# A change to a kernel

A Trainium2 kernel in raw Bass. Each change is traced through the code before it is run; then its result is given, and at the end why.

## The reference

~~~python
import numpy as np
import jax
import jax.numpy as jnp
def _softmax(x, axis=-1):
    return jax.nn.softmax(x, axis=axis)
def _gelu(x):
    return jax.nn.gelu(x, approximate=True)
def _silu(x):
    return jax.nn.silu(x)
def _sigmoid(x):
    return jax.nn.sigmoid(x)
def _layernorm(x, axis=-1, eps=1e-05):
    m = jnp.mean(x, axis=axis, keepdims=True)
    v = jnp.var(x, axis=axis, keepdims=True)
    return (x - m) / jnp.sqrt(v + eps)
def _scatter_add(tgt, idx, src, axis=0):
    return tgt.at[idx].add(src)
def _segment_sum(src, seg, n):
    return jax.ops.segment_sum(src, seg, n)
kernel_name = 'mk_rec_standalone_d1_rec_r8_6adf0b'
def setup_inputs(seed: int=0):
    np.random.seed(seed)
    _w = jnp.asarray
    def _rec_inputs():
        import jax
        import jax.numpy as jnp
        _rk = jax.random.key(seed)
        r_x = -0.000611745 + 1.00059 * jax.random.normal(jax.random.fold_in(_rk, 1), (512, 39, 64), jnp.float32)
        return r_x
    r_x = _rec_inputs()
    def _L0_rec_setup():
        import jax, jax.numpy as jnp
        import numpy as np
        B, M, D = (1024, 39, 64)
        H1, H2 = (128, 128)
        def _cin_forward(x, Ws):
            x0 = x
            h = x
            outs = []
            for W in Ws:
                h = jnp.einsum('bid,bjd,ijh->bhd', x0, h, W)
                outs.append(h)
            out = jnp.concatenate(outs, axis=1)
            return out.sum(axis=-1)
        key = jax.random.key(seed)
        kx, k0, k1 = jax.random.split(key, 3)
        x = jax.random.normal(kx, (B, M, D), dtype=jnp.float32)
        W0 = jax.random.uniform(k0, (M, M, H1), minval=-0.05, maxval=0.05, dtype=jnp.float32)
        W1 = jax.random.uniform(k1, (M, H1, H2), minval=-0.05, maxval=0.05, dtype=jnp.float32)
        return {'x': x, 'W0': W0, 'W1': W1}
    _L0_rec_all = _L0_rec_setup()
    _L0_rec_in = {k: v for k, v in _L0_rec_all.items() if k in ('W0', 'W1')}
    del _L0_rec_all
    return {'r_x': r_x, 'L0_rec_W0': _L0_rec_in['W0'], 'L0_rec_W1': _L0_rec_in['W1']}
def reference(r_x, L0_rec_W0, L0_rec_W1):
    import jax
    import jax.numpy as jnp
    def _L0_rec_ref(x, W0, W1):
        import jax, jax.numpy as jnp
        import numpy as np
        B, M, D = (1024, 39, 64)
        H1, H2 = (128, 128)
        def _cin_forward(x, Ws):
            x0 = x
            h = x
            outs = []
            for W in Ws:
                h = jnp.einsum('bid,bjd,ijh->bhd', x0, h, W)
                outs.append(h)
            out = jnp.concatenate(outs, axis=1)
            return out.sum(axis=-1)
        return _cin_forward(x, (W0, W1))
    y = _L0_rec_ref(r_x, L0_rec_W0, L0_rec_W1)
    return y
_drawn_inputs = setup_inputs
def setup_inputs(seed=0):
    import zlib
    import numpy as np
    out = dict(_drawn_inputs(seed))
    spreads = {}
    factors = {}
    for name, (base, spread) in spreads.items():
        noise = np.random.default_rng([zlib.crc32(name.encode()), seed]).standard_normal(out[name].shape)
        drawn = base * np.exp(spread * noise) if base else spread * noise
        out[name] = jnp.asarray(drawn.astype(out[name].dtype))
    for name, factor in factors.items():
        out[name] = (out[name] * factor).astype(out[name].dtype)
    return out
~~~

## The kernel

This version passes the check below.

~~~python
from contextlib import ExitStack
import concourse.bass as bass
from concourse import mybir
F32 = mybir.dt.float32
ALU = mybir.AluOpType
FIELDS = 39
ONE = 39
HALF = 20
QUARTER = 10
EIGHTH = 5
W_ROWS = 110
X_ROWS = 100
TRI0 = 20
RECT0 = 60
PART = 64
W_FIRST = 60
X_FIRST = 50
W_SPAN = PART + W_ROWS - W_FIRST
X_SPAN = PART + X_ROWS - X_FIRST
RECT_AT = PART
def w_pairs(half):
    base = half * HALF
    rows = [(base + f, base + f) for f in range(HALF)]
    rows += [(base + EIGHTH * e + j, base + EIGHTH * e + k) for e in range(4) for k in range(1, EIGHTH) for j in range(k)]
    rows += [(base + QUARTER * q + a, base + QUARTER * q + EIGHTH + c)
             for q in range(2) for a in range(EIGHTH) for c in range(EIGHTH)]
    assert len(rows) == W_ROWS
    return rows
def x_pairs(half):
    base = half * HALF
    return [(base + a, base + QUARTER + c) for a in range(QUARTER) for c in range(QUARTER)]
def place(row, first):
    return row if row < first else PART + row - first
def cin_kernel(nc: bass.Bass, x_dense: bass.AP, x_single: bass.AP, w0_square: bass.AP, w0_rows: bass.AP,
               w1: bass.AP, c1_one: bass.AP, c1_first: bass.AP, c1_second: bass.AP, out: bass.AP):
    P, ALL_PAIRS, SLOTS = x_dense.shape
    HID = w1.shape[2]
    PAIRS = 64
    HALF_PAIRS = PAIRS // 2
    BATCHES = ALL_PAIRS // PAIRS
    B = 2 * PAIRS
    BANK = 512
    RING = 7
    PROD = HALF_PAIRS * W_ROWS
    PRODS = 3
    TILES = 4
    WORDS = 53120
    assert SLOTS == 40 and B == P == HID == 128
    ctx = ExitStack()
    with ctx:
        def sem(name):
            return ctx.enter_context(nc.semaphore(name))
        arena = ctx.enter_context(nc.sbuf_tensor("arena", [P, WORDS], F32))
        used = [0]
        def take(words):
            at = used[0]
            used[0] += words
            assert used[0] <= WORDS
            return at
        def view(start, *dims, rows=(0, P)):
            ap = [[WORDS, rows[1] - rows[0]]] + [[step, count] for step, count in dims]
            return bass.AP(arena, rows[0] * WORDS + start, ap)
        c_w0 = [take(SLOTS * HID)]
        c_xa0 = take(HALF * HID)
        c_w0.append(take(SLOTS * HID))
        c_xb0 = take(HALF * 2 * HID)
        s_w0 = take(SLOTS * B)
        s_x0 = take(21 * B)
        prod0 = [take(PROD) for _ in range(PRODS)]
        single0 = take(2 * PAIRS * SLOTS)
        dense0 = [take(HALF_PAIRS * SLOTS) for _ in range(4)]
        ident0 = take(HID)
        out_sb0 = take(2 * HID)
        one_c0 = take(TILES * HID)
        w1_0 = take(FIELDS * HID)
        w0_row0 = take(2 * (W_SPAN + X_SPAN))
        PAIR_SPAN = W_SPAN + X_SPAN
        OTHERS = [FIELDS - HALF, HALF]
        Y_WIDTH = [HALF * n + QUARTER * QUARTER for n in OTHERS]
        w0_raw0 = dense0[0]
        w0_row_raw0 = w0_raw0 + SLOTS * SLOTS
        assert w0_row_raw0 + 4 * PAIR_SPAN <= dense0[2]
        w0_sym0 = c_xa0
        y0 = [c_w0[1], prod0[0]]
        assert y0[0] + HALF * Y_WIDTH[0] <= s_w0 and y0[1] + HALF * Y_WIDTH[1] <= single0
        z_other0 = [s_w0, c_w0[1]]
        z_own0 = [s_w0 + OTHERS[0] * PAIR_SPAN, dense0[2]]
        one_second0 = z_own0[0] + HALF * W_SPAN
        assert one_second0 + TILES * HID <= prod0[0] and z_own0[1] + HALF * W_SPAN <= ident0
        assert z_other0[1] + OTHERS[1] * PAIR_SPAN <= c_xb0
        c1_second0 = prod0[2]
        banks = [ctx.enter_context(nc.psum_tensor(f"stage{i}", [P, BANK], F32)) for i in range(RING)]
        out_ps = ctx.enter_context(nc.psum_tensor("out_ps", [P, BANK], F32))
        ident_zeroed = sem("ident_zeroed")
        ident_ready = sem("ident_ready")
        single_zeroed = sem("single_zeroed")
        z_zeroed = sem("z_zeroed")
        w0_loaded = sem("w0_loaded")
        w0_ready = sem("w0_ready")
        w1_loaded = [sem(f"w1_loaded{i}") for i in range(3)]
        one_loaded = sem("one_loaded")
        one_ready = sem("one_ready")
        c1_first_loaded = sem("c1_first_loaded")
        c1_second_loaded = sem("c1_second_loaded")
        c1_ready = sem("c1_ready")
        z_ready = sem("z_ready")
        filled = sem("filled")
        emptied = sem("emptied")
        dense_loaded = [sem(f"dense_loaded{i}") for i in range(4)]
        single_loaded = [sem(f"single_loaded{i}") for i in range(2)]
        prod_ready = sem("prod_ready")
        batch_done = sem("batch_done")
        out_copied = sem("out_copied")
        out_stored = sem("out_stored")
        W1_PIECES = [(0, 10), (10, 20), (20, FIELDS)]
        PASSES = BATCHES * TILES
        UNITS = 2 * PASSES
        ROWS = [W_ROWS, X_ROWS, W_ROWS, X_ROWS + 9]
        FIRST_PART = [W_FIRST, X_FIRST, W_FIRST, X_FIRST]
        SPAN = [PART + r - f for r, f in zip(ROWS, FIRST_PART)]
        FIRST = [0, 20, 0, 0]
        COUNT = [SLOTS, 20, SLOTS, 21]
        GROUP = [6, 12, 6, 12]
        def groups(tile):
            return [(t, min(GROUP[tile], PAIRS - t)) for t in range(0, PAIRS, GROUP[tile])]
        def in_fours(kind, n):
            return [(kind, i, min(4, n - i)) for i in range(0, n, 4)]
        def weight_banks(half):
            own = FIELDS - OTHERS[half]
            return in_fours("x", OTHERS[half]) + in_fours("other", OTHERS[half]) + in_fours("own", own)
        def first_field(half, kind):
            return HALF * (half if kind == "own" else 1 - half)
        def slot_of(field):
            return field if field < HALF else field + 1
        SETUP_BANKS = FIELDS + sum(len(weight_banks(h)) for h in range(2))
        def banks_through(p):
            counts = [len(groups(t)) for t in range(TILES)]
            return SETUP_BANKS + (p + 1) // TILES * sum(counts) + sum(counts[:(p + 1) % TILES])
        def banks_through_unit(u):
            p, hf = divmod(u, 2)
            if hf:
                return banks_through(p)
            return banks_through(p - 1) + (HALF_PAIRS - 1) // GROUP[p % TILES] + 1
        block = ctx.enter_context(nc.Block())
        @block.gpsimd
        def _(pool):
            ident = view(ident0, (1, HID))
            nc.gpsimd.memset(ident, 0.0).then_inc(ident_zeroed, 1)
            pool.wait_ge(ident_zeroed, 1)
            nc.gpsimd.affine_select(out=ident, in_=ident, compare_op=ALU.not_equal, fill=1.0, base=0,
                                    pattern=[[-1, HID]], channel_multiplier=1).then_inc(ident_ready, 1)
            def zero_between(h):
                for at, rows in ((W_FIRST, PART - W_FIRST), (W_SPAN + X_FIRST, PART - X_FIRST)):
                    nc.gpsimd.memset(view(z_other0[h] + at, (PAIR_SPAN, OTHERS[h]), (1, rows)), 0.0)\
                        .then_inc(z_zeroed, 1)
            for h in range(2):
                nc.gpsimd.memset(view(z_own0[h], (1, HALF * W_SPAN)), 0.0).then_inc(z_zeroed, 1)
            zero_between(0)
            nc.gpsimd.memset(view(y0[1] + (HALF - 1) * Y_WIDTH[1], (1, Y_WIDTH[1])), 0.0).then_inc(z_zeroed, 1)
            nc.gpsimd.memset(view(single0, (1, 2 * PAIRS * SLOTS)), 0.0).then_inc(single_zeroed, 1)
            pool.wait_ge(z_ready, 1)
            zero_between(1)
        @block.sync
        def _(sp):
            def load_dense(n, hf):
                slot = 2 * (n % 2) + hf
                t0 = n * PAIRS + hf * HALF_PAIRS
                sp.dma_start(view(dense0[slot], (SLOTS, HALF_PAIRS), (1, SLOTS)), x_dense[:, t0:t0 + HALF_PAIRS, :])\
                    .then_inc(dense_loaded[slot], 16)
            def load_single(n, hf):
                t0 = n * PAIRS + hf * HALF_PAIRS
                for s in range(2):
                    rows = (s * P // 2, (s + 1) * P // 2)
                    sp.dma_start(view(single0 + (s * PAIRS + hf * HALF_PAIRS) * SLOTS, (SLOTS, HALF_PAIRS), (1, SLOTS),
                                      rows=rows), x_single[rows[0]:rows[1], t0:t0 + HALF_PAIRS, :])\
                        .then_inc(single_loaded[hf], 16)
            sp.dma_start(view(w0_raw0, (1, SLOTS * SLOTS)), w0_square).then_inc(w0_loaded, 16)
            sp.dma_start(view(w0_row_raw0, (1, 4 * PAIR_SPAN)), w0_rows).then_inc(w0_loaded, 16)
            for i, (f0, f1) in enumerate(W1_PIECES):
                sp.dma_start(view(w1_0 + f0 * HID, (HID, f1 - f0), (1, HID)), w1[:, f0:f1, :])\
                    .then_inc(w1_loaded[i], 16)
            sp.dma_start(view(one_c0, (HID, TILES), (1, HID)), c1_one[0]).then_inc(one_loaded, 16)
            sp.dma_start(view(one_second0, (HID, TILES), (1, HID)), c1_one[1]).then_inc(one_loaded, 16)
            sp.wait_ge(w0_ready, 2)
            for hf in range(2):
                load_dense(0, hf)
            sp.wait_ge(single_zeroed, 1)
            for hf in range(2):
                load_single(0, hf)
            sp.wait_ge(z_ready, 1)
            sp.dma_start(view(c_xb0, (2 * HID, HALF), (1, 2 * HID)), c1_first).then_inc(c1_first_loaded, 16)
            sp.wait_ge(z_ready, 2)
            sp.dma_start(view(c1_second0, (HID, HALF), (1, HID)), c1_second).then_inc(c1_second_loaded, 16)
            for n in range(1, BATCHES):
                for hf in range(2):
                    if n == 1:
                        sp.wait_ge(filled, banks_through_unit(0))
                    else:
                        sp.wait_ge(prod_ready, (n - 1) * 2 * TILES)
                    load_dense(n, hf)
                for hf in range(2):
                    sp.wait_ge(filled, banks_through_unit((n * TILES - 1) * 2 + hf))
                    load_single(n, hf)
        @block.vector
        def _(dve):
            dve.wait_ge(w0_loaded, 32)
            nc.vector.tensor_tensor(view(w0_sym0, (SLOTS, SLOTS), (1, SLOTS)), view(w0_raw0, (SLOTS, SLOTS), (1, SLOTS)),
                                    view(w0_raw0, (1, SLOTS), (SLOTS, SLOTS)), ALU.add).then_inc(w0_ready, 1)
            nc.vector.tensor_tensor(view(w0_row0, (1, 2 * PAIR_SPAN)), view(w0_row_raw0, (1, 2 * PAIR_SPAN)),
                                    view(w0_row_raw0 + 2 * PAIR_SPAN, (1, 2 * PAIR_SPAN)), ALU.add).then_inc(w0_ready, 1)
            dve.wait_ge(one_loaded, 32)
            one_c = view(one_c0, (1, TILES * HID))
            nc.vector.tensor_tensor(one_c, one_c, view(one_second0, (1, TILES * HID)), ALU.add).then_inc(one_ready, 1)
            def mixed_weights(half):
                n, width, y, zf, zn = OTHERS[half], Y_WIDTH[half], y0[half], z_other0[half], z_own0[half]
                near = y + HALF * n
                add = nc.vector.tensor_tensor
                for part in range(2):
                    f = EIGHTH * part
                    add(view(zf + W_SPAN + PART * part, (QUARTER, EIGHTH), (1, QUARTER), (PAIR_SPAN, n)),
                        view(y + f * width + QUARTER * n, (width, EIGHTH), (n, QUARTER), (1, n)),
                        view(y + QUARTER * width + f * n, (n, EIGHTH), (width, QUARTER), (1, n)), ALU.add)
                for q in range(2):
                    row, f = RECT_AT + q * EIGHTH * EIGHTH, QUARTER * q
                    add(view(zf + row, (EIGHTH, EIGHTH), (1, EIGHTH), (PAIR_SPAN, n)),
                        view(y + f * width + (f + EIGHTH) * n, (width, EIGHTH), (n, EIGHTH), (1, n)),
                        view(y + (f + EIGHTH) * width + f * n, (n, EIGHTH), (width, EIGHTH), (1, n)), ALU.add)
                    add(view(zn + (1 - q) * QUARTER * W_SPAN + row, (EIGHTH, EIGHTH), (1, EIGHTH), (W_SPAN, QUARTER)),
                        view(near + f * width + EIGHTH * QUARTER, (width, EIGHTH), (QUARTER, EIGHTH), (1, QUARTER)),
                        view(near + (f + EIGHTH) * width, (QUARTER, EIGHTH), (width, EIGHTH), (1, QUARTER)), ALU.add)
                for k in range(1, EIGHTH):
                    row = TRI0 + k * (k - 1) // 2
                    step = EIGHTH * (width + n)
                    add(view(zf + row, (10, 4), (1, k), (PAIR_SPAN, n)),
                        view(y + k * width, (step, 4), (n, k), (1, n)),
                        view(y + k * n, (step, 4), (width, k), (1, n)), ALU.add)
                    step = EIGHTH * (width + QUARTER)
                    for q in range(2):
                        f = QUARTER * q
                        add(view(zn + (1 - q) * QUARTER * W_SPAN + row + 20 * q, (10, 2), (1, k), (W_SPAN, QUARTER)),
                            view(near + (f + k) * width, (step, 2), (QUARTER, k), (1, QUARTER)),
                            view(near + f * width + k * QUARTER, (step, 2), (width, k), (1, QUARTER)), ALU.add)
                for q in range(2):
                    nc.vector.tensor_copy(
                        view(zn + (1 - q) * QUARTER * W_SPAN + QUARTER * q, (1, QUARTER), (W_SPAN, QUARTER)),
                        view(near + QUARTER * q * width, (width + QUARTER, QUARTER), (1, QUARTER)))
                nc.vector.tensor_copy(view(zf, (1, HALF), (PAIR_SPAN, n)), view(y, (width + n, HALF), (1, n)))\
                    .then_inc(z_ready, 1)
            def products(u):
                tile, hf = u // 2 % TILES, u % 2
                slot = 2 * (u // (2 * TILES) % 2) + hf
                if u // 2 % TILES == 0:
                    dve.wait_ge(dense_loaded[slot], 16 * (u // (4 * TILES) + 1))
                if u >= PRODS:
                    dve.wait_ge(filled, banks_through_unit(u - PRODS))
                x, to = dense0[slot] + HALF * (tile // 2), prod0[u % PRODS]
                T = (SLOTS, HALF_PAIRS)
                TO = (W_ROWS, HALF_PAIRS)
                mult = nc.vector.tensor_tensor
                if tile % 2:
                    if tile == 3:
                        nc.vector.tensor_copy(view(to + X_ROWS, TO, (1, 9)), view(x + QUARTER, T, (1, 9)))
                    mult(view(to, TO, (QUARTER, QUARTER), (1, QUARTER)), view(x, T, (1, QUARTER), (0, QUARTER)),
                         view(x + QUARTER, T, (0, QUARTER), (1, QUARTER)), ALU.mult).then_inc(prod_ready, 1)
                    return
                mult(view(to, TO, (1, HALF)), view(x, T, (1, HALF)), view(x, T, (1, HALF)), ALU.mult)
                for k in range(1, EIGHTH):
                    mult(view(to + TRI0 + k * (k - 1) // 2, TO, (10, 4), (1, k)), view(x, T, (EIGHTH, 4), (1, k)),
                         view(x + k, T, (EIGHTH, 4), (0, k)), ALU.mult)
                for q in range(2):
                    done = mult(view(to + RECT0 + q * EIGHTH * EIGHTH, TO, (EIGHTH, EIGHTH), (1, EIGHTH)),
                                view(x + QUARTER * q, T, (1, EIGHTH), (0, EIGHTH)),
                                view(x + QUARTER * q + EIGHTH, T, (0, EIGHTH), (1, EIGHTH)), ALU.mult)
                done.then_inc(prod_ready, 1)
            dve.wait_ge(z_zeroed, 5)
            dve.wait_ge(emptied, HALF)
            mixed_weights(0)
            dve.wait_ge(emptied, FIELDS)
            dve.wait_ge(z_ready, 1)
            mixed_weights(1)
            dve.wait_ge(z_ready, 2)
            for u in range(UNITS):
                if u == 2:
                    dve.wait_ge(c1_first_loaded, 16)
                    dve.wait_ge(c1_second_loaded, 16)
                    c1 = view(c_xb0, (2 * HID, HALF), (1, HID))
                    nc.vector.tensor_tensor(c1, c1, view(c1_second0, (HID, HALF), (1, HID)), ALU.add).then_inc(c1_ready, 1)
                    dve.wait_ge(c1_ready, 1)
                products(u)
        @block.scalar
        def _(act):
            g = 0
            for f in range(FIELDS):
                half = f // HALF
                width = Y_WIDTH[half]
                if f == HALF:
                    act.wait_ge(z_zeroed, 5)
                act.wait_ge(filled, g + 1)
                nc.scalar.copy(view(y0[half] + (f - half * HALF) * width, (1, width)), banks[g % RING][:, 0:width])\
                    .then_inc(emptied, 1)
                g += 1
            for half in range(2):
                for kind, i, n in weight_banks(half):
                    act.wait_ge(filled, g + 1)
                    rows = X_SPAN if kind == "x" else W_SPAN
                    field = first_field(half, kind) + i
                    if kind != "x":
                        to, step = c_w0[half] + slot_of(field) * HID, HID
                    elif half == 0:
                        to, step = c_xa0 + (1 + i) * HID, HID
                    else:
                        to, step = c_xb0 + 2 * HID * i + HID, 2 * HID
                        if i == 0:
                            act.wait_ge(c1_first_loaded, 16)
                    nc.scalar.copy(view(to, (step, n), (1, HID), rows=(0, rows)),
                                   banks[g % RING][0:rows, 0:n * HID].rearrange("p (s h) -> p s h", h=HID))\
                        .then_inc(emptied, 1)
                    g += 1
            def take_out(n):
                act.wait_ge(batch_done, n + 1)
                if n >= 1:
                    act.wait_ge(out_stored, 16 * n)
                nc.scalar.copy(view(out_sb0, (1, 2 * HID)), out_ps[:, 0:2 * HID]).then_inc(out_copied, 1)
                act.wait_ge(out_copied, n + 1)
                act.dma_start(out[n * B:(n + 1) * B, :], view(out_sb0, (1, 2 * HID))).then_inc(out_stored, 16)
            for p in range(PASSES):
                n, tile = divmod(p, TILES)
                rows, count = SPAN[tile], COUNT[tile]
                for t, some in groups(tile):
                    act.wait_ge(filled, g + 1)
                    nc.scalar.copy(view((s_x0 if tile % 2 else s_w0) + 2 * t, (B, count), (1, 2 * some), rows=(0, rows)),
                                   banks[g % RING][0:rows, 0:count * 2 * some].rearrange("p (s b) -> p s b", b=2 * some))\
                        .then_inc(emptied, 1)
                    g += 1
                if tile == 0 and n >= 1:
                    take_out(n - 1)
            take_out(BATCHES - 1)
            act.wait_ge(out_stored, 16 * BATCHES)
        @block.tensor
        def _(pe):
            def claim(g):
                if g >= RING:
                    pe.wait_ge(emptied, g - RING + 1)
                return banks[g % RING]
            g = 0
            pe.wait_ge(w0_ready, 2)
            for f in range(FIELDS):
                for i, (f0, _) in enumerate(W1_PIECES):
                    if f == f0:
                        pe.wait_ge(w1_loaded[i], 16)
                half = f // HALF
                n, base = OTHERS[half], HALF * half
                q = (f - base) // QUARTER
                bank = claim(g)
                w = view(w1_0 + f * HID, (1, HID))
                nc.tensor.matmul(bank[:, 0:HALF * n].rearrange("p (g i) -> p g i", i=n), w,
                                 view(w0_sym0 + base * SLOTS + HALF * (1 - half), (SLOTS, HALF), (1, n)),
                                 start=True, stop=True)
                nc.tensor.matmul(bank[:, HALF * n:Y_WIDTH[half]].rearrange("p (g i) -> p g i", i=QUARTER), w,
                                 view(w0_sym0 + (base + QUARTER * q) * SLOTS + base + QUARTER * (1 - q),
                                      (SLOTS, QUARTER), (1, QUARTER)), start=True, stop=True).then_inc(filled, 1)
                g += 1
            pe.wait_ge(ident_ready, 1)
            for half in range(2):
                pe.wait_ge(z_ready, half + 1)
                if half == 1:
                    pe.wait_ge(z_zeroed, 7)
                for kind, i0, n in weight_banks(half):
                    bank = claim(g)
                    rows = X_SPAN if kind == "x" else W_SPAN
                    first = W_SPAN if kind == "x" else 0
                    for m in range(n):
                        i = i0 + m
                        z = z_own0[half] + i * W_SPAN if kind == "own" else z_other0[half] + i * PAIR_SPAN + first
                        to = bank[0:rows, m * HID:(m + 1) * HID]
                        nc.tensor.matmul(to, view(w0_row0 + half * PAIR_SPAN + first, (1, rows)),
                                         view(w1_0 + (first_field(half, kind) + i) * HID, (1, HID)), start=True, stop=False)
                        done = nc.tensor.matmul(to, view(z, (1, rows)), view(ident0, (1, HID)), start=False, stop=True)
                    done.then_inc(filled, 1)
                    g += 1
            def sum_pair(p, t, g):
                tile = p % TILES
                rows, count, first = ROWS[tile], COUNT[tile], FIRST[tile]
                hf, in_unit = divmod(t, HALF_PAIRS)
                t0 = t // GROUP[tile] * GROUP[tile]
                some = min(GROUP[tile], PAIRS - t0)
                bank = claim(g) if t == t0 else banks[g % RING]
                if in_unit == 0:
                    if tile == 0:
                        pe.wait_ge(single_loaded[hf], 32 * (p // TILES + 1))
                    pe.wait_ge(prod_ready, 2 * p + hf + 1)
                for part, (r0, r1) in enumerate([(0, FIRST_PART[tile]), (FIRST_PART[tile], rows)]):
                    done = nc.tensor.matmul(
                        bank[PART * part:PART * part + r1 - r0, 0:count * 2 * some]
                        .rearrange("p (i b) -> p b i", b=2 * some)[:, 2 * (t - t0):2 * (t - t0) + 2, :],
                        view(prod0[(2 * p + hf) % PRODS] + in_unit * W_ROWS + r0, (1, r1 - r0)),
                        view(single0 + t * SLOTS + first, (PAIRS * SLOTS, 2), (1, count)), start=True, stop=True)
                if t < t0 + some - 1:
                    return g
                done.then_inc(filled, 1)
                return g + 1
            def weigh(p, s):
                n, tile = divmod(p, TILES)
                rows = SPAN[tile]
                if s == 0:
                    pe.wait_ge(emptied, banks_through(p))
                    if tile == 0:
                        if n == 0:
                            pe.wait_ge(one_ready, 1)
                        else:
                            pe.wait_ge(out_copied, n)
                    if p == 3:
                        pe.wait_ge(c1_ready, 1)
                    if p < TILES:
                        pe.wait_ge(emptied, SETUP_BANKS)
                sums = view((s_x0 if tile % 2 else s_w0) + s * B, (1, B), rows=(0, rows))
                if s == (0 if tile == 1 else 20):
                    w, to = view(one_c0 + tile * HID, (1, HID), rows=(0, rows)), out_ps[:, 0:HID]
                elif tile == 3:
                    w, to = view(c_xb0 + 2 * HID * s, (1, 2 * HID), rows=(0, rows)), out_ps[:, 0:2 * HID]
                else:
                    c0 = c_xa0 if tile == 1 else c_w0[tile // 2]
                    w, to = view(c0 + s * HID, (1, HID), rows=(0, rows)), out_ps[:, HID:2 * HID]
                last = tile == TILES - 1 and s == COUNT[tile] - 1
                done = nc.tensor.matmul(to, sums, w, start=tile == 0 and s == 0, stop=last, skip_group_check=True)
                if last:
                    done.then_inc(batch_done, 1)
            for p in range(PASSES):
                for t in range(PAIRS):
                    g = sum_pair(p, t, g)
                if p >= 1:
                    for s in range(COUNT[(p - 1) % TILES]):
                        weigh(p - 1, s)
            for s in range(COUNT[TILES - 1]):
                weigh(PASSES - 1, s)
def kernel(r_x, L0_rec_W0, L0_rec_W1):
    import numpy as _np
    import concourse.bacc as _bacc
    from concourse import mybir as _mybir
    from concourse.bass_utils import run_bass_kernel_spmd as _run
    x, w0, w1 = (_np.asarray(a) for a in (r_x, L0_rec_W0, L0_rec_W1))
    batch, fields, dim = x.shape
    hid = w0.shape[2]
    f32 = _np.float32
    by_row = x.reshape(batch // 2, 2, fields, dim).transpose(1, 3, 0, 2).reshape(2 * dim, batch // 2, fields)
    ones = _np.ones((2 * dim, batch // 2, 1), f32)
    square = _np.zeros((hid, 40, 40), f32)
    square[:, :fields, :fields] = w0.transpose(2, 0, 1)
    rows, one = _np.zeros((2, hid, 2, W_SPAN + X_SPAN), f32), _np.zeros((2, 128, 4, hid), f32)
    for half in range(2):
        for r, (f, g) in enumerate(w_pairs(half) + x_pairs(half)):
            if f == ONE or g == ONE:
                continue
            is_x = r >= W_ROWS
            row = place(r - W_ROWS, X_FIRST) if is_x else place(r, W_FIRST)
            tile, r = 2 * half + is_x, row + W_SPAN * is_x
            rows[0, :, half, r] = one[0, row, tile] = w0[f, g]
            if f != g:
                rows[1, :, half, r] = one[1, row, tile] = w0[g, f]
    c1_first, c1_second = _np.zeros((128, HALF, 2 * hid), f32), _np.zeros((128, HALF, hid), f32)
    for r, f in [(r, f) for r, (f, g) in enumerate(x_pairs(1)) if g == ONE] + [(X_ROWS + m, 30 + m) for m in range(9)]:
        c1_first[place(r, X_FIRST), :, :hid] = w0[f, :HALF]
        c1_second[place(r, X_FIRST)] = w0[:HALF, f]
    laid_out = (("x_dense", _np.concatenate([by_row, ones], 2)),
                ("x_single", _np.concatenate([by_row[:, :, :HALF], ones, by_row[:, :, HALF:]], 2)),
                ("w0_square", square.reshape(hid, -1)), ("w0_rows", rows.transpose(1, 0, 2, 3).reshape(hid, -1)),
                ("w1", w1.transpose(1, 0, 2)), ("c1_one", one), ("c1_first", c1_first), ("c1_second", c1_second))
    nc = _bacc.Bacc("TRN2", target_bir_lowering=False, num_devices=1)
    arrays, args = {}, []
    for name, a in laid_out:
        a = _np.ascontiguousarray(a)
        arrays[f"in_{name}"] = a
        args.append(nc.dram_tensor(f"in_{name}", a.shape, _mybir.dt.from_np(a.dtype), kind="ExternalInput").ap())
    out_shape = (batch, w0.shape[2] + w1.shape[2])
    args.append(nc.dram_tensor("out", out_shape, _mybir.dt.float32, kind="ExternalOutput").ap())
    cin_kernel(nc, *args)
    r = _run(nc, [arrays], core_ids=[0])
    return r.results[0]["out"]
~~~

## The check

Each version is built for the chip and then run in the instruction-level simulator with its race detector on. The run must end, and the outputs must be finite and agree with the reference within bounds. A version can fail by a data race, a semaphore race, a deadlock, NaN or inf, wrong values, a read of memory that it has not written, or a refusal by the build. The simulator fills memory that was never written with NaN and refuses most reads of bytes that still belong to an earlier tile.

## Change 1, to the kernel above

~~~diff
--- before.py
+++ after.py
@@ -112,6 +112,8 @@
         batch_done = sem("batch_done")
         out_copied = sem("out_copied")
         out_stored = sem("out_stored")
+        WARM_ROUNDS, WARM_PAIRS, WARM_WIDTH = 4, 8, 115
+        WARM_PARTS = [[(0, 115)], [(0, 115)], [(0, 49), (49, 115)], [(0, 67), (67, 115)]]
         W1_PIECES = [(0, 10), (10, 20), (20, FIELDS)]
         PASSES = BATCHES * TILES
         UNITS = 2 * PASSES
@@ -144,6 +146,7 @@
         block = ctx.enter_context(nc.Block())
         @block.gpsimd
         def _(pool):
+            nc.gpsimd.memset(view(single0, (1, 2 * PAIRS * SLOTS)), 0.0).then_inc(single_zeroed, 1)
             ident = view(ident0, (1, HID))
             nc.gpsimd.memset(ident, 0.0).then_inc(ident_zeroed, 1)
             pool.wait_ge(ident_zeroed, 1)
@@ -157,7 +160,6 @@
                 nc.gpsimd.memset(view(z_own0[h], (1, HALF * W_SPAN)), 0.0).then_inc(z_zeroed, 1)
             zero_between(0)
             nc.gpsimd.memset(view(y0[1] + (HALF - 1) * Y_WIDTH[1], (1, Y_WIDTH[1])), 0.0).then_inc(z_zeroed, 1)
-            nc.gpsimd.memset(view(single0, (1, 2 * PAIRS * SLOTS)), 0.0).then_inc(single_zeroed, 1)
             pool.wait_ge(z_ready, 1)
             zero_between(1)
         @block.sync
@@ -185,6 +187,7 @@
             for hf in range(2):
                 load_dense(0, hf)
             sp.wait_ge(single_zeroed, 1)
+            sp.wait_ge(filled, 1)
             for hf in range(2):
                 load_single(0, hf)
             sp.wait_ge(z_ready, 1)
@@ -342,6 +345,17 @@
                 if g >= RING:
                     pe.wait_ge(emptied, g - RING + 1)
                 return banks[g % RING]
+            pe.wait_ge(single_zeroed, 1)
+            with pe.Fori(0, WARM_ROUNDS):
+                for r in range(WARM_PAIRS):
+                    for strip, parts in enumerate(WARM_PARTS):
+                        for c0, c1 in parts:
+                            for s in range(2):
+                                rows = (s * P // 2, (s + 1) * P // 2)
+                                nc.tensor.matmul(
+                                    (out_ps, banks[RING - 1])[s][32 * strip:32 * strip + 32, c0:c1],
+                                    view(single0 + 32 * (r + strip), (1, 32), rows=rows),
+                                    view(single0 + r * WARM_WIDTH + c0, (1, c1 - c0), rows=rows), start=True, stop=True)
             g = 0
             pe.wait_ge(w0_ready, 2)
             for f in range(FIELDS):
~~~

### Trace

1. Hunks in order.
 - Constants `WARM_ROUNDS, WARM_PAIRS, WARM_WIDTH = 4, 8, 115` and `WARM_PARTS`: four strips, column ranges within 0..115.
 - The pool block: the `single0` memset with its `single_zeroed` increment moves from after the `y0[1]` memset to the front.
 - The sync block: `sp.wait_ge(filled, 1)` is added before the two `load_single(0, hf)`.
 - The tensor block: a wait on `single_zeroed`, then a `pe.Fori` of four rounds of matmuls that read `single0` and write `out_ps` and `banks[6]`, before the first setup matmul.

2. Initialisation of the operands. The stationary read is `single0 + 32 * (r + strip)`, 32 words. At r=0, strip=0 it is words 0..31; at r=4, strip=1 it is 160..191; at r=7, strip=3 it is 320..351. The moving read is `single0 + r * 115 + c0`: words 0..114 at r=0, 460..574 at r=4, 805..919 at r=7. The memset covers 2*64*40 = 5120 words on all 128 partitions. `pe.wait_ge(single_zeroed, 1)` stands before the loop, and the increment sits on the memset itself. Every word read is zero, so every product is 0, not NaN.

3. Can the first single load overwrite words that a warm matmul still reads? `load_single(0, hf)` writes `single0` rows 0..63 and 64..127, from word 0 in slot order, so it hits the warm words. The new line is `sp.wait_ge(filled, 1)`. `filled` is incremented only by PE, first on the second matmul of setup field 0, after all four rounds in program order. The Trainium skill's TensorE page says that matmuls start and complete in program order, with only weight loads pulled ahead. A later matmul's completion therefore covers the earlier operand reads. That closes the write after read.

4. Does that wait create a cycle? The first setup bank needs `single_zeroed`, `w0_ready` 2 and `w1_loaded[0]`; `claim(0)` waits on nothing. `w0_ready` needs the two w0 loads, and these and the w1 loads are issued by SP earlier than the new wait. The memset is the pool's first instruction and waits on nothing. No edge leads back to a single load or to the later c1 loads. The additional wait is met.

5. Does anything lean on the old place of the memset? The old `single_zeroed` came after the ident, z and y memsets, and SP waited on it. Those other writes have their own waits: PE waits `ident_ready`; DVE waits `z_zeroed` 5 before `mixed_weights(0)`; ACT waits `z_zeroed` 5 at f == HALF; PE waits 7 for half 1. The five increments are two own regions, two from `zero_between(0)` and one for y, unchanged; `zero_between(1)` makes seven.

 SP's c1 load into `prod0[2]` overlaps the y0[1] tail, but waits `z_ready` 2, which follows DVE's wait on `z_zeroed` 5. The dense load at n=0 goes to slots 0 and 1, while `z_own0[1]` begins at `dense0[2]`. So no removed order is needed.

6. Does `single0` alias a region in use early? y0[1] takes 20*500 = 10000 words from `prod0[0]`, and the three product buffers hold 3*3520 = 10560, ending at `single0`. The z and one regions from `s_w0` take 19*228 + 20*114 + 512 = 7124 words of 7808. `z_own0[1]` starts past `single0`, at `dense0[2]`. Moving the memset forward therefore overwrites no live data.

7. PSUM between row tiles. s=0 has operands on partitions 0..63 and writes `out_ps`; s=1 has them on 64..127 and writes `banks[6]`. Different row tiles may not access one bank at the same time. Here each row tile keeps its own bank throughout: strip 0, strip 2's two parts and strip 3 alike. Within one bank, strips are on different quadrants, and rounds repeat in order on one row tile. No conflict found.

8. PSUM against other engines. ACT first reads `out_ps` after `batch_done` 1, and `banks[6]` after `filled` 7. Both lie after the warm loop on PE. At g=6 `claim` waits on nothing, and the full-height setup matmul (K=128) overwrites bank 6. It includes the row groups that the warm matmuls used, so it follows them in order on the same engine.

9. Do the leftover written bits spoil the first result? Warm matmuls leave bits set in `out_ps` columns 0..114, all quadrants. The first weigh is tile 0, s=0, with `start=True`, into `out_ps[:, 128:256]` with M=128. By the Trainium skill's PSUM page that clears the bits of the whole bank in all four quadrants. At s=20 the `start=False` write to columns 0..127 then finds clear bits and overwrites. Bank 6's g=6 write at f=6 (half 0) has two matmuls with `start=True` and disjoint columns 0..379 and 380..479. Its 480 columns cover every warm column. The values are unaffected.

10. Operand legality. The outputs are `[32*strip:32*strip+32, c0:c1]`, at most 115 fp32 columns in one bank. The stationary and moving operands share the partition range, 64 rows from 0 or 64, and M=32. The strip 3 output starts at partition 96. The skill lists 0/32/64/96 as tile positions and ties the column tile to the output's start, so 96 with 32 partitions fits. The builder's own checks on 96 and on a 64-row by 32-column tile are not printed, and remain a residual risk.

11. `with pe.Fori(0, WARM_ROUNDS)` does not bind the index, and no operand depends on it. The body holds no semaphore operation, so no count changes between rounds: 8 × 2 × 6 = 96 matmuls a round, 384 in all. How the loop is built inside a block is not printed.

12. Weighing. No ordering gap, uninitialised read or altered sum was found. The riskiest new access is the warm read of `single0` against the first single load, closed by `sp.wait_ge(filled, 1)`. What remains is a refusal of the partition-96 output or of the loop. The forecast is that it passes, with a build refusal as the likeliest alternative.

Verdict before the run: it passes the check (chance of passing: 80 in 100).

### Result

The version passed the check. It also gave the right result on a Trainium2 chip.

## Why change 1 passed

A near version failed with a data race:

~~~text
PsumBankConflict: PSUM bank conflict (core 0): PE WRITE(out_ps) and the earlier PE WRITE(out_ps) both use PSUM bank 7, partitions 0-31, and nothing orders them: the earlier instruction is PE instruction #1 and engine PE is only synchronized with PE instructions through #0. PSUM collision: two Tensor Engine matmuls from different row tiles (stationary operands at SBUF partitions 0 and 64, tiling mode 64x32) write the same PSUM bank quadrant (partitions 0-31 and 0-31) without ordering. The PE array runs different row tiles of one tiling mode concurrently; on trn2 this is NRT error 1004 (PSUM_COLLISION) at 4 or more fp32 columns per matmul and silently wrong sums at 1-2 columns.
[cut]
~~~

From that version to this one:

~~~diff
--- before.py
+++ after.py
@@ -188,4 +188,5 @@
                 load_dense(0, hf)
             sp.wait_ge(single_zeroed, 1)
+            sp.wait_ge(filled, 1)
             for hf in range(2):
                 load_single(0, hf)
@@ -353,5 +354,5 @@
                                 rows = (s * P // 2, (s + 1) * P // 2)
                                 nc.tensor.matmul(
-                                    out_ps[32 * strip:32 * strip + 32, s * WARM_WIDTH + c0:s * WARM_WIDTH + c1],
+                                    (out_ps, banks[RING - 1])[s][32 * strip:32 * strip + 32, c0:c1],
                                     view(single0 + 32 * (r + strip), (1, 32), rows=rows),
                                     view(single0 + r * WARM_WIDTH + c0, (1, c1 - c0), rows=rows), start=True, stop=True)
~~~

The easiest place to break was PSUM. Each warm step issues two matmuls back to back, with operands at partitions 0 and 64: two row tiles, writing the same 32 output partitions. The PSUM page says different row tiles may not access one bank at the same time, and that software must order them.

Here `(out_ps, banks[RING - 1])[s][32 * strip:32 * strip + 32, c0:c1]` gives each row tile its own bank. In the near version both wrote `out_ps`, separated only by columns through `s * WARM_WIDTH`. Its message reports just that: PE writes to `out_ps`, bank 7, partitions 0-31, "stationary operands at SBUF partitions 0 and 64". The pair is likely the `s` = 0 and `s` = 1 matmuls of strip 0 in the first trip. Disjoint columns do not help, since the rule goes by bank and quadrant.

The other changed line, `sp.wait_ge(filled, 1)`, holds the single loads back. The first one writes rows 0 to 63, words 0 to 1279 of `single0`, while the warm reads on those rows span words 0 to 919. `filled` first rises on a matmul after the loop, and the TensorE page says matmuls complete in program order. The printed message does not concern this wait; dropping it alone was not run.

The reused banks stay sound: field 6 and the first `weigh` matmul both start with `start=True`.

The trace in hindsight. Step 7 decided it, with step 3 closing the SBUF side.

Step 3 is false in "rows 0..63 and 64..127, from word 0": the load for rows 64 to 127 starts at word 64 * 40 = 2560, beyond the warm reads, so only the rows 0 to 63 load with `hf` = 0 overlaps them.

Step 9 is false in "columns 0..114, all quadrants": `WARM_PARTS` splits strips 2 and 3, and by the PSUM page the second part's `start=True` clears the first's bits, leaving 49 to 114 and 67 to 114. Its conclusion stands, as the first `weigh` clears all quadrants.

Steps 10 and 11 left the builder's view of the partition-96 output and of `pe.Fori` open; the accepted build settles both, and the chip run gave the right result.

To carry over. When matmuls of one tiling mode on different row ranges of the array are added back to back, check that they do not write the same PSUM bank quadrant without ordering, since separate columns of one bank do not keep them apart. Check too that a later load into their operand waits on the last of them or on a matmul issued after them.
